# A change to a kernel

A Trainium2 kernel in Tile for eight cores. Each change is traced through the code before it is run; then its result is given, and at the end why.

## The inputs

From the reference program:

~~~python
kernel_name = 'mk_conv_seq_d2_conv_nchw512_956cf8'
~~~

The reference program's inputs, by name, type and shape, before any split over the cores:

~~~text
x: bfloat16 [8, 512, 32, 32]
L0_conv_Wq: bfloat16 [512, 512]
L0_conv_bq: bfloat16 [512]
L0_conv_Wk: bfloat16 [512, 512]
L0_conv_bk: bfloat16 [512]
L0_conv_Wv: bfloat16 [512, 512]
L0_conv_bv: bfloat16 [512]
L0_conv_Wo: bfloat16 [512, 512]
L0_conv_bo: bfloat16 [512]
L0_conv_gamma: bfloat16 [512]
L0_conv_beta: bfloat16 [512]
L1_conv_gamma: bfloat16 [512]
L1_conv_beta: bfloat16 [512]
L1_conv_wq: bfloat16 [512, 512]
L1_conv_bq: bfloat16 [512]
L1_conv_wk: bfloat16 [512, 512]
L1_conv_bk: bfloat16 [512]
L1_conv_wv: bfloat16 [512, 512]
L1_conv_bv: bfloat16 [512]
L1_conv_wp: bfloat16 [512, 512]
L1_conv_bp: bfloat16 [512]
~~~

## The kernel

This version passes the check below.

~~~python
from concourse import bass, mybir
from concourse.kernels.custom_comms.mesh import tile_mesh_allgather_device
from concourse.masks import make_identity
from concourse.replica_groups import get_dma_mask_from_physical, logical_to_physical_core_id
BF = mybir.dt.bfloat16
F32 = mybir.dt.float32
AF = mybir.ActivationFunctionType
ALU = mybir.AluOpType
ENG = mybir.EngineType
AX = mybir.AxisListType
P = 128
C = 512
N = 1024
CC = 4
NH = 8
HD = 64
EPS = 1e-5
SAFE = 64.0
GS = 2
GROUPS = [list(range(8))]
BLOCKS = [(0, 256), (256, 256), (512, 256), (768, 256)]
PIECES = [(0, 0, 4), (1, 0, 4), (2, 0, 2), (2, 2, 4), (3, 0, 1), (3, 1, 2), (3, 2, 3), (3, 3, 4)]
def input_shard_spec():
    return {"x": (("core_a", "core_b", "hbm"), None, None, None)}
def kernel(tc, ins, outs):
    nc = tc.nc
    out_v = outs[0].rearrange("r (a p) h w -> p (r a) (h w)", p=P)
    out_r = outs[0].rearrange("r (a p) h w -> p r a (h w)", p=P)
    x_v = ins["x"][0].rearrange("(a p) h w -> p a (h w)", p=P)
    def nat(name):
        return ins[name].rearrange("(a p) c -> p a c", p=P)
    with (
        tc.sbuf_pool(name="keep", bufs=1) as keep,
        tc.sbuf_pool(name="small", bufs=4) as small,
        tc.psum_pool(name="pss", bufs=3) as pss,
        tc.psum_pool(name="psm", bufs=2) as psm,
        tc.manual_schedule(engines={ENG.PE, ENG.Activation}),
    ):
        def s_tile():
            return pss.tile([P, 2, 512], F32, name="s")
        def m_tile(shape, dt=F32):
            return psm.tile(shape, dt, name="m", tag="m")
        xs = keep.tile([P, CC, N], BF, name="xs")
        qT = [keep.tile([P, N], BF, name=f"qT{p}") for p in range(4)]
        kT = [keep.tile([P, N], BF, name=f"kT{p}") for p in range(4)]
        V = keep.tile([P, 8, NH, HD + 1], BF, name="V")
        WoT = keep.tile([P, CC, C], BF, name="WoT")
        MT = keep.tile([P, CC, C], BF, name="MT")
        WpT = keep.tile([P, CC, C], BF, name="WpT")
        x1 = keep.tile([P, CC, N], BF, name="x1")
        cols = keep.tile([P, 40], F32, name="cols")
        colsb = keep.tile([P, 40], BF, name="colsb")
        idn = keep.tile([P, P], BF, name="idn")
        onesc = keep.tile([P, P], BF, name="onesc")
        ones = keep.tile([P, P], BF, name="ones")
        gmat = keep.tile([P, P], F32, name="gmat")
        nhalf = keep.tile([P, CC], F32, name="nhalf")
        hmat = keep.tile([P, P], F32, name="hmat")
        onesf = keep.tile([P, P], F32, name="onesf")
        idnf = keep.tile([P, P], F32, name="idnf")
        okc = keep.tile([P, 4], F32, name="okc")
        bq2 = keep.tile([P, CC], F32, name="bq2")
        bv2 = keep.tile([P, CC], F32, name="bv2")
        bv2b = keep.tile([P, CC], BF, name="bv2b")
        bo2 = keep.tile([P, CC], F32, name="bo2")
        u1 = keep.tile([P, CC], F32, name="u1")
        bp2 = keep.tile([P, CC], F32, name="bp2")
        A1 = keep.tile([P, CC], F32, name="A1")
        B1 = keep.tile([P, CC], F32, name="B1")
        VEC = ["L0_conv_gamma", "L0_conv_beta", "L0_conv_bq", "L0_conv_bv", "L0_conv_bo", "L1_conv_gamma", "L1_conv_beta", "L1_conv_bq", "L1_conv_bv", "L1_conv_bp"]
        ix = {n: i * 4 for i, n in enumerate(VEC)}
        def col(name, a):
            return cols[:, ix[name] + a: ix[name] + a + 1]
        def colb(name, a):
            return colsb[:, ix[name] + a: ix[name] + a + 1]
        def gn_affine(pool, gps):
            gam = cols[:, ix["L1_conv_gamma"]:ix["L1_conv_gamma"] + 4].unsqueeze(2)
            bet = cols[:, ix["L1_conv_beta"]:ix["L1_conv_beta"] + 4].unsqueeze(2)
            gs = pool.tile([P, CC, 2], F32, name="gs")
            nc.vector.tensor_copy(gs[:], gps[:])
            gv = pool.tile([P, CC, 1], F32, name="gv")
            m3 = pool.tile([P, CC, 1], F32, name="m3")
            nc.vector.tensor_tensor(m3[:], gs[:, :, 0:1], gs[:, :, 0:1], ALU.mult)
            nc.vector.scalar_tensor_tensor(gv[:], gs[:, :, 1:2], EPS, m3[:], op0=ALU.add, op1=ALU.subtract)
            nc.gpsimd.tensor_tensor(gv[:], gv[:], nhalf[:].unsqueeze(2), ALU.pow)
            nc.vector.scalar_tensor_tensor(m3[:], gs[:, :, 0:1], -1.0, gam, op0=ALU.mult, op1=ALU.mult)
            nc.vector.tensor_tensor(A1[:].unsqueeze(2), gv[:], gam, ALU.mult)
            nc.vector.tensor_tensor(m3[:], m3[:], gv[:], ALU.mult)
            nc.vector.tensor_tensor(B1[:].unsqueeze(2), m3[:], bet, ALU.add)
        with tc.sbuf_pool(name="l0", bufs=1) as l0, tc.sbuf_pool(name="ptp", bufs=4) as ptp:
            WqT = l0.tile([P, CC, C], BF, name="WqT")
            WkT = l0.tile([P, CC, C], BF, name="WkT")
            WvT = l0.tile([P, CC, C], BF, name="WvT")
            wv1 = l0.tile([P, CC, C], BF, name="wv1")
            wp1T = l0.tile([P, CC, C], BF, name="wp1T")
            wq1 = l0.tile([P, CC, C], BF, name="wq1")
            wk1 = l0.tile([P, CC, C], BF, name="wk1")
            xn = l0.tile([P, CC, N], BF, name="xn")
            o_sb = [l0.tile([P, 8, P], BF, name=f"o{p}") for p in range(4)]
            oT = [l0.tile([P, N], BF, name=f"oT{p}") for p in range(4)]
            vta = l0.tile([12, P], BF, name="vta")
            vtb = l0.tile([28, P], BF, name="vtb")
            def vec_load(i):
                t, j = (vta, i) if i < 3 else (vtb, i - 3)
                nc.sync.dma_start(out=t[4 * j:4 * j + 4, :], in_=ins[VEC[i]].rearrange("(a p) -> a p", p=P))
            for c in range(CC):
                nc.sync.dma_start(out=xs[:, c, :], in_=x_v[:, c, :])
            for i in range(3):
                vec_load(i)
            nc.sync.dma_start(out=wq1[:], in_=nat("L1_conv_wq"))
            nc.sync.dma_start(out=wk1[:], in_=nat("L1_conv_wk"))
            nc.sync.dma_start_transpose(out=WqT[:], in_=ins["L0_conv_Wq"][:, :])
            nc.sync.dma_start_transpose(out=WkT[:], in_=ins["L0_conv_Wk"][:, :])
            nc.sync.dma_start_transpose(out=WvT[:], in_=ins["L0_conv_Wv"][:, :])
            for i in range(3, len(VEC)):
                vec_load(i)
            nc.sync.dma_start_transpose(out=WoT[:], in_=ins["L0_conv_Wo"][:, :])
            nc.sync.dma_start_transpose(out=wp1T[:], in_=ins["L1_conv_wp"][:, :])
            nc.sync.dma_start(out=wv1[:], in_=nat("L1_conv_wv"))
            nc.vector.memset(onesc[:], 1.0 / C)
            warm = l0.tile([P, 512], BF, name="warm")
            nc.vector.memset(warm[:], 0.0)
            nc.vector.memset(ones[:], 1.0)
            nc.vector.memset(nhalf[:], -0.5)
            epst = l0.tile([P, 1], F32, name="epst")
            nc.vector.memset(epst[:], EPS)
            lnw = l0.tile([P, 1], F32, name="lnw")
            nc.scalar.activation(lnw[:], epst[:], AF.Ln)
            def warm_pe(k):
                w = s_tile()
                for i in range(k):
                    nc.tensor.matmul(w[:, i % 2, :], onesc[:], warm[:], start=True, stop=True)
            make_identity(nc, idn[:])
            nc.vector.memset(gmat[:], 1.0 / 16)
            g3 = gmat[:].rearrange("p (g i) -> p g i", i=16)
            nc.gpsimd.affine_select(out=g3, in_=g3, compare_op=ALU.is_ge, fill=0.0, base=0,
                                    pattern=[[-16, 8], [0, 16]], channel_multiplier=1)
            nc.gpsimd.affine_select(out=g3, in_=g3, compare_op=ALU.is_ge, fill=0.0, base=15,
                                    pattern=[[16, 8], [0, 16]], channel_multiplier=-1)
            nc.vector.memset(hmat[:], 0.0)
            nc.vector.memset(onesf[:], 1.0)
            nc.gpsimd.tensor_copy(idnf[:], idn[:])
            for j in range(2):
                nc.vector.memset(hmat[j * HD:(j + 1) * HD, j * HD:(j + 1) * HD], HD ** -0.5)
            nc.vector.memset(V[:, :, :, HD:HD + 1], 1.0)
            sq = l0.tile([P, CC, N], BF, name="sq")
            warm_pe(6)
            mean_ps, ex2_ps = s_tile(), s_tile()
            for c in range(CC):
                nc.vector.tensor_tensor(sq[:, c, :], xs[:, c, :], xs[:, c, :], ALU.mult)
            def stat_mm(ps, src, c):
                for h in range(2):
                    nc.tensor.matmul(ps[:, h, :], onesc[:], src[:, c, h * 512:(h + 1) * 512],
                                     start=(c == 0), stop=(c == CC - 1))
            for ps, src, c in ((mean_ps, xs, 0), (ex2_ps, sq, 0), (mean_ps, xs, 1), (mean_ps, xs, 2), (ex2_ps, sq, 1),
                               (mean_ps, xs, 3), (ex2_ps, sq, 2), (ex2_ps, sq, 3)):
                stat_mm(ps, src, c)
            def vec_cols(t, o, n):
                m = m_tile([P, n], BF)
                nc.tensor.transpose(m[:], t[:], idn[0:n, 0:n])
                nc.vector.tensor_copy(cols[:, o:o + n], m[:])
                nc.vector.tensor_copy(colsb[:, o:o + n], m[:])
            vec_cols(vta, 0, 12)
            warm_pe(6)
            mean = l0.tile([P, N], BF, name="mean")
            msq = l0.tile([P, 2, 512], F32, name="msq")
            var = [l0.tile([P, 512], F32, name=f"var{h}") for h in range(2)]
            rstd = [l0.tile([P, 512], BF, name=f"rstd{h}") for h in range(2)]
            for h in range(2):
                nc.scalar.activation(msq[:, h, :], mean_ps[:, h, :], AF.Square)
            for h in range(2):
                nc.scalar.copy(mean[:, h * 512:(h + 1) * 512], mean_ps[:, h, :])
            for h in range(2):
                nc.vector.scalar_tensor_tensor(var[h][:], ex2_ps[:, h, :], 0.0, msq[:, h, :],
                                               op0=ALU.max, op1=ALU.subtract)
                nc.vector.tensor_scalar(var[h][:], var[h][:], 0.0, None, op0=ALU.max)
            for h in range(2):
                nc.scalar.activation(var[h][:], var[h][:], AF.Ln, bias=epst[:])
            for h in range(2):
                nc.scalar.activation(rstd[h][:], var[h][:], AF.Exp, scale=-0.5)
            for h in range(2):
                sl = slice(h * 512, (h + 1) * 512)
                for c in range(CC):
                    (nc.vector, nc.gpsimd)[h].tensor_tensor(xn[:, c, sl], xs[:, c, sl], mean[:, sl], ALU.subtract)
                    nc.vector.tensor_scalar(xn[:, c, sl], xn[:, c, sl], col("L0_conv_gamma", c), None, op0=ALU.mult)
                for c in range(CC):
                    nc.vector.tensor_tensor(xn[:, c, sl], xn[:, c, sl], rstd[h][:], ALU.mult)
            gm = {}
            kS = sq
            def qk_quantum(p, which, h):
                w, dst = ((WqT, qT), (WkT, kT))[which]
                m = m_tile([P, 512])
                for c in range(CC):
                    nc.tensor.matmul(m[:], w[:, c, p * P:(p + 1) * P], xn[:, c, h * 512:(h + 1) * 512],
                                     start=(c == 0), stop=(c == CC - 1))
                if p == 0 and which == 0:
                    nc.scalar.activation(dst[p][:, h * 512:(h + 1) * 512], m[:], AF.Identity, bias=bq2[:, p:p + 1])
                elif p == 0:
                    nc.scalar.copy(dst[p][:, h * 512:(h + 1) * 512], m[:])
                elif which == 0:
                    nc.vector.tensor_scalar(dst[p][:, h * 512:(h + 1) * 512], m[:], bq2[:, p:p + 1], None, op0=ALU.add)
                else:
                    nc.vector.tensor_copy(dst[p][:, h * 512:(h + 1) * 512], m[:])
                if h == 0:
                    gm[p, which] = small.tile([P, 2], F32, name=f"gm{which}")
                nc.vector.tensor_reduce(gm[p, which][:, h:h + 1], dst[p][:, h * 512:(h + 1) * 512], axis=AX.X,
                                        op=ALU.max, apply_absolute_value=True)
            def guard(p):
                gq, gk = gm[p, 0], gm[p, 1]
                mq = small.tile([P, 1], F32, name="mq")
                nc.vector.tensor_tensor(mq[:], gq[:, 0:1], gq[:, 1:2], ALU.max)
                prod = small.tile([P, 1], F32, name="prod")
                nc.vector.tensor_scalar(prod[:], gk[:, 0:1], gk[:, 1:2], mq[:], op0=ALU.max, op1=ALU.mult)
                m = m_tile([P, 1])
                nc.tensor.matmul(m[:], hmat[:], prod[:], start=True, stop=True)
                nc.vector.tensor_scalar(okc[:, p:p + 1], m[:], SAFE, None, op0=ALU.is_le)
                for h in range(2):
                    nc.vector.tensor_scalar(kS[:, p, h * 512:(h + 1) * 512], kT[p][:, h * 512:(h + 1) * 512],
                                            okc[:, p:p + 1], None, op0=ALU.mult)
            def v_quantum(nt):
                m = m_tile([P, 512])
                for c in range(CC):
                    nc.tensor.matmul(m[:], xn[:, c, nt * P:(nt + 1) * P], WvT[:, c, :],
                                     start=(c == 0), stop=(c == CC - 1))
                nc.vector.tensor_copy(V[:, nt, :, 0:HD], m[:].rearrange("p (h d) -> p h d", d=HD))
            PT = {}
            def s_unit_mm(p, h, kt):
                s = s_tile()
                for j in range(2):
                    nc.tensor.matmul(s[:, j, :], kS[j * HD:(j + 1) * HD, p, kt * P:(kt + 1) * P],
                                     qT[p][j * HD:(j + 1) * HD, h * 512:(h + 1) * 512], start=True, stop=True)
                return s
            def s_unit_exp(s, p, h, kt):
                if (p, h) not in PT:
                    PT[p, h] = ptp.tile([P, 8, 2, 512], BF, name="PT")
                nc.scalar.activation(PT[p, h][:, kt, :, :], s[:], AF.Exp, scale=HD ** -0.5)
            def pv_quantum(p, h, j):
                m = m_tile([P, 4, HD + 1])
                for qt in range(4):
                    for kt in range(8):
                        nc.tensor.matmul(m[:, qt, :], PT[p, h][:, kt, j, qt * P:(qt + 1) * P],
                                         V[:, kt, 2 * p + j, :], start=(kt == 0), stop=(kt == 7))
                rd = small.tile([P, 4, 1], F32, name="rd")
                nc.vector.reciprocal(rd[:], m[:, :, HD:HD + 1])
                nc.vector.tensor_tensor(o_sb[p][:, h * 4:(h + 1) * 4, j * HD:(j + 1) * HD], m[:, :, 0:HD],
                                        rd[:].to_broadcast([P, 4, HD]), ALU.mult)
            def t_quantum(p, h):
                m = m_tile([P, 4, P], BF)
                for qt in range(4):
                    nc.tensor.transpose(m[:, qt, :], o_sb[p][:, h * 4 + qt, :], idn[:])
                nc.vector.tensor_copy(oT[p][:, h * 512:(h + 1) * 512], m[:].rearrange("p a b -> p (a b)"))
            def fold2(dst, lhs, rhs, c0):
                m = s_tile()
                for i in range(2):
                    c = c0 + i
                    for a in range(CC):
                        nc.tensor.matmul(m[:, i, :], lhs[:, a, c * P:(c + 1) * P], rhs[:, a, :],
                                         start=(a == 0), stop=(a == CC - 1))
                nc.scalar.copy(dst[:, c0:c0 + 2, :], m[:])
            def bias_fold(dst, w, vec, add):
                m = m_tile([P, CC])
                for oc in range(CC):
                    for a in range(CC):
                        nc.tensor.matmul(m[:, oc:oc + 1], w[:, a, oc * P:(oc + 1) * P],
                                         vec[:, a:a + 1] if isinstance(vec, bass.AP) else colb(vec, a),
                                         start=(a == 0), stop=(a == CC - 1))
                if add is None:
                    nc.vector.tensor_copy(dst[:], m[:])
                else:
                    nc.vector.tensor_tensor(dst[:], m[:], cols[:, ix[add]:ix[add] + 4], ALU.add)
            def qk_fill(p):
                return [lambda p=p, w=w, h=h: qk_quantum(p, w, h) for h in range(2) for w in range(2)]
            def v_fill(lo, hi):
                return [lambda nt=nt: v_quantum(nt) for nt in range(lo, hi)]
            def pv_fill(p, h):
                return [lambda p=p, h=h, j=j: pv_quantum(p, h, j) for j in range(2)]
            def t_fill(p, h):
                return [lambda p=p, h=h: t_quantum(p, h)]
            fold2(MT, wq1, wk1, 0)
            bias_fold(bq2, WqT, "L0_conv_beta", "L0_conv_bq")
            qk_quantum(0, 0, 0)
            qk_quantum(0, 1, 0)
            v_quantum(0)
            qk_quantum(0, 1, 1)
            qk_quantum(0, 0, 1)
            for nt in range(1, 4):
                v_quantum(nt)
            guard(0)
            v_quantum(4)
            fills = []
            def at(pos, f):
                fills.append((pos, f))
            def gd(p):
                return lambda: guard(p)
            f = qk_fill(1)
            v = v_fill(5, 8)
            c = pv_fill(0, 0)
            for pos, q in ((2, v[0]), (4, f[0]), (4, f[1]), (6, f[2]), (8, f[3]), (8, v[1]), (10, v[2]), (12, c[0]),
                           (12, gd(1)), (14, c[1]), (16, lambda: vec_cols(vtb, 12, 28))):
                at(pos, q)
            for p in (1, 2):
                f, b_, c = qk_fill(p + 1), pv_fill(p - 1, 1), pv_fill(p, 0)
                for pos, q in ((2, t_fill(p - 1, 0)[0]), (2, f[0]), (4, b_[0]), (4, f[1]), (6, f[2]), (8, f[3]), (8, b_[1]),
                               (10, c[0]), (12, t_fill(p - 1, 1)[0]), (12, gd(p + 1)), (14 if p == 1 else 18, c[1])):
                    at(16 * p + pos, q)
            bfold = [lambda: (bias_fold(bv2, WvT, "L0_conv_beta", "L0_conv_bv"),
                              nc.vector.tensor_copy(bv2b[:], bv2[:])),
                     lambda: bias_fold(bo2, WoT, bv2b[:], "L0_conv_bo")]
            wo0 = [lambda oc=oc: wo_quantum(oc, 0) for oc in range(CC)]
            b_, c = pv_fill(2, 1), pv_fill(3, 0)
            for pos, q in ((52, b_[0]), (52, t_fill(2, 0)[0]), (54, b_[1]), (56, bfold[0]), (56, t_fill(2, 1)[0]),
                           (58, c[0]), (58, bfold[1]), (60, c[1]), (62, t_fill(3, 0)[0]), (62, wo0[0]),
                           (64, wo0[1]), (64, wo0[2]), (64, wo0[3])):
                at(pos, q)
            stats = l0.tile([P, CC, 2, 6], F32, name="stats")
            def wo_quantum(oc, h):
                m = m_tile([P, 512])
                for p in range(4):
                    nc.tensor.matmul(m[:], WoT[:, p, oc * P:(oc + 1) * P], oT[p][:, h * 512:(h + 1) * 512],
                                     start=(p == 0), stop=(p == 3))
                sl = slice(h * 512, (h + 1) * 512)
                nc.vector.scalar_tensor_tensor(x1[:, oc, sl], m[:], bo2[:, oc:oc + 1], xs[:, oc, sl],
                                               op0=ALU.add, op1=ALU.add)
                nc.vector.bn_stats(stats[:, oc, h, :], x1[:, oc, sl])
            units = [(p, h, kt) for p in range(4) for h in range(2) for kt in range(8)]
            done = 0
            for g in range(0, 64, GS):
                grp = units[g:g + GS]
                ss = [s_unit_mm(*u) for u in grp]
                for sg, u in zip(ss, grp):
                    s_unit_exp(sg, *u)
                while done < len(fills) and fills[done][0] <= min(g + GS, 64):
                    fills[done][1]()
                    done += 1
            assert done == len(fills)
            for j in range(2):
                pv_quantum(3, 1, j)
            fold2(MT, wq1, wk1, 2)
            t_quantum(3, 1)
            for oc in range(CC):
                wo_quantum(oc, 1)
            mv = l0.tile([P, CC, 2], F32, name="mv")
            for oc in range(CC):
                nc.vector.bn_aggr(mv[:, oc, :], stats[:, oc, :, :])
            m2 = l0.tile([P, CC, 1], F32, name="m2")
            nc.vector.tensor_tensor(m2[:], mv[:, :, 0:1], mv[:, :, 0:1], ALU.mult)
            nc.vector.tensor_tensor(mv[:, :, 1:2], mv[:, :, 1:2], m2[:], ALU.add)
            fold2(WpT, wv1, wp1T, 0)
            gps = m_tile([P, CC, 2])
            nc.tensor.matmul(gps[:].rearrange("p a b -> p (a b)"), gmat[:], mv[:].rearrange("p a b -> p (a b)"),
                             start=True, stop=True)
            fold2(WpT, wv1, wp1T, 2)
            bias_fold(u1, wk1, "L1_conv_bq", None)
            bias_fold(bp2, wp1T, "L1_conv_bv", "L1_conv_bp")
            gn_affine(l0, gps)
        with (
            tc.sbuf_pool(name="l1", bufs=1, reuse_waits="tile") as l1,
            tc.sbuf_pool(name="l1b", bufs=2, reuse_waits="tile") as l1b,
        ):
            h1 = [l1.tile([P, N], BF, name=f"h1_{c}") for c in range(CC)]
            q1 = [l1.tile([P, N], BF, name=f"q1_{c}") for c in range(CC)]
            v1 = l1.tile([P, 8, C], BF, name="v1")
            sc1 = l1.tile([P, 1], F32, name="sc1")
            sq1 = l1.tile([P, 2, CC, N], BF, name="sq1")
            xr = l1.tile([P, CC, N], BF, name="xr")
            P1 = [l1.tile([P, 8, nb], BF, name=f"P1_{b}") for b, (n0, nb) in enumerate(BLOCKS)]
            ob = [l1.tile([P, hi - lo, BLOCKS[b][1]], BF, name=f"ob_{i}") for i, (b, lo, hi) in enumerate(PIECES)]
            gath = [l1.tile([P, 7, hi - lo, BLOCKS[b][1]], BF, name=f"ga_{i}") for i, (b, lo, hi) in enumerate(PIECES)]
            def make_h1():
                for h in range(2):
                    sl = slice(h * 512, (h + 1) * 512)
                    for c in range(CC):
                        if c % 2 == 0:
                            nc.vector.tensor_scalar(h1[c][:, sl], x1[:, c, sl], A1[:, c:c + 1], B1[:, c:c + 1],
                                                    op0=ALU.mult, op1=ALU.add)
                        else:
                            nc.scalar.activation(h1[c][:, sl], x1[:, c, sl], AF.Identity,
                                                 scale=A1[:, c:c + 1], bias=B1[:, c:c + 1])
            make_h1()
            def q1_quantum(oc, h):
                m = m_tile([P, 512])
                for c in range(CC):
                    nc.tensor.matmul(m[:], MT[:, c, oc * P:(oc + 1) * P], h1[c][:, h * 512:(h + 1) * 512],
                                     start=(c == 0), stop=(c == CC - 1))
                nc.vector.tensor_scalar(q1[oc][:, h * 512:(h + 1) * 512], m[:], u1[:, oc:oc + 1], None, op0=ALU.add)
            def v1_quantum(nt):
                m = m_tile([P, 512])
                for c in range(CC):
                    nc.tensor.matmul(m[:], h1[c][:, nt * P:(nt + 1) * P], WpT[:, c, :],
                                     start=(c == 0), stop=(c == CC - 1))
                nc.scalar.copy(v1[:, nt, :], m[:])
            def make_q1():
                for h in range(2):
                    for oc in range(CC):
                        q1_quantum(oc, h)
                for c in range(CC):
                    nc.vector.tensor_scalar(xr[:, c, :], x1[:, c, :], bp2[:, c:c + 1], None, op0=ALU.add)
            make_q1()
            def s1_unit(b, u):
                n0, nb = BLOCKS[b]
                per = 512 // nb
                s = s_tile()
                for i in range(2 * per):
                    mt = u * 2 * per + i
                    for c in range(CC):
                        nc.tensor.matmul(s[:, i // per, (i % per) * nb:(i % per + 1) * nb],
                                         h1[c][:, mt * P:(mt + 1) * P], q1[c][:, n0:n0 + nb],
                                         start=(c == 0), stop=(c == CC - 1))
                nc.scalar.activation(
                    P1[b][:, u * 2 * per:(u + 1) * 2 * per, :].rearrange("p a n -> p (a n)"),
                    s[:].rearrange("p a n -> p (a n)"), AF.Exp, scale=sc1[:])
            rds = {}
            def den1(b):
                n0, nb = BLOCKS[b]
                d = m_tile([P, nb])
                if b < nblk - 1:
                    t4 = l1b.tile([P, 4, nb], BF, name="t4")
                    nc.vector.tensor_tensor(t4[:], P1[b][:, 0:4, :], P1[b][:, 4:8, :], ALU.add)
                    t2 = l1b.tile([P, 2, nb], BF, name="t2")
                    nc.vector.tensor_tensor(t2[:], t4[:, 0:2, :], t4[:, 2:4, :], ALU.add)
                    t1 = l1b.tile([P, 1, nb], BF, name="t1")
                    nc.vector.tensor_tensor(t1[:], t2[:, 0:1, :], t2[:, 1:2, :], ALU.add)
                    nc.tensor.matmul(d[:], ones[:], t1[:, 0, :], start=True, stop=True)
                else:
                    for mt in range(8):
                        nc.tensor.matmul(d[:], ones[:], P1[b][:, mt, :], start=(mt == 0), stop=(mt == 7))
                rds[b] = l1b.tile([P, nb], F32, name="rden")
                nc.vector.reciprocal(rds[b][:], d[:])
            def pv1(b, oc, npo):
                n0, nb = BLOCKS[b]
                m = m_tile([P, npo, nb])
                for i in range(npo):
                    for mt in range(8):
                        nc.tensor.matmul(m[:, i, :], v1[:, mt, (oc + i) * P:(oc + i + 1) * P], P1[b][:, mt, :],
                                         start=(mt == 0), stop=(mt == 7))
                t = l1b.tile([P, npo, nb], BF, name="t")
                nc.vector.tensor_tensor(t[:], m[:], rds[b][:].unsqueeze(1).to_broadcast([P, npo, nb]), ALU.mult)
                i, lo = next((i, lo) for i, (pb, lo, hi) in enumerate(PIECES) if pb == b and lo <= oc < hi)
                nc.vector.tensor_tensor(ob[i][:, oc - lo:oc - lo + npo, :], t[:], xr[:, oc:oc + npo, n0:n0 + nb], ALU.add)
            nblk = len(BLOCKS)
            nu = [8 * nb // 1024 for _, nb in BLOCKS]
            for i, src in enumerate((h1, q1)):
                for c in range(CC):
                    nc.scalar.activation(sq1[:, i, c, :], src[c][:], AF.Square)
            for nt in range(4):
                v1_quantum(nt)
            nrm = m_tile([P, 2, 8])
            for i in range(2):
                for nt in range(8):
                    for c in range(CC):
                        nc.tensor.matmul(nrm[:, i, nt:nt + 1], sq1[:, i, c, nt * P:(nt + 1) * P], ones[:, 0:1],
                                         start=(c == 0), stop=(c == CC - 1))
            nmax = l1.tile([P, 2], F32, name="nmax")
            nc.vector.tensor_reduce(nmax[:], nrm[:], axis=AX.X, op=ALU.max)
            gmax = l1.tile([1, 2], F32, name="gmax")
            v1_quantum(4)
            ntr = m_tile([1, 2, P])
            for i in range(2):
                nc.tensor.transpose(ntr[:, i, :], nmax[:, i:i + 1], idnf[:])
            okps = m_tile([1, 4])
            nc.tensor.matmul(okps[:], onesf[:, 0:1], okc[:], start=True, stop=True)
            nc.vector.tensor_reduce(gmax[:], ntr[:], axis=AX.X, op=ALU.max)
            okall = l1.tile([1, 5], F32, name="okall")
            nc.vector.tensor_scalar(gmax[:], gmax[:], 1e15, None, op0=ALU.min)
            nc.vector.tensor_scalar(gmax[:, 0:1], gmax[:, 0:1], gmax[:, 1:2], None, op0=ALU.mult)
            nc.vector.tensor_scalar(okall[:, 4:5], gmax[:, 0:1], SAFE * SAFE * C, None, op0=ALU.is_le)
            for nt in range(5, 7):
                v1_quantum(nt)
            okb = m_tile([P, 1])
            nc.tensor.matmul(okb[:], onesf[0:1, :], okall[:, 4:5], start=True, stop=True)
            nc.vector.tensor_scalar(sc1[:], okb[:], C ** -0.5, None, op0=ALU.mult)
            v1_quantum(7)
            nc.vector.tensor_scalar(okall[:, 0:4], okps[:], P - 0.5, None, op0=ALU.is_ge)
            okm = l1.tile([1, 1], F32, name="okm")
            nc.vector.tensor_reduce(okm[:], okall[:], axis=AX.X, op=ALU.min)
            okr = l1.tile([1, 8, 1], F32, name="okr")
            tile_mesh_allgather_device(tc, okr[:], okm[:], "R p f -> S p R f", replica_groups=GROUPS)
            nc.vector.tensor_reduce(okm[:], okr[:].rearrange("p r f -> p (r f)"), axis=AX.X, op=ALU.min)
            oki = l1.tile([1, 1], mybir.dt.int32, name="oki")
            nc.vector.tensor_copy(oki[:], okm[:])
            all_safe = nc.values_load(oki[0:1, 0:1], min_val=0, max_val=1)
            s1_unit(0, 0)
            s1_unit(0, 1)
            for b in range(nblk):
                if b + 1 < nblk:
                    s1_unit(b + 1, 0)
                    den1(b)
                    pv1(b, 0, 2)
                    s1_unit(b + 1, 1)
                    pv1(b, 2, 2)
                else:
                    den1(b)
                    for oc in range(CC):
                        pv1(b, oc, 1)
            with tc.collective(replica_groups=GROUPS, shared_outs=[g[:] for g in gath], sems=len(PIECES)) as cc:
                for arm in tc.SwitchCoreId([ENG.Pool, ENG.SP], n=128):
                    rank = arm.logical % 8
                    base = arm.logical - rank
                    if rank == 0:
                        cc.wait_entry_barrier(synchronizes=[g[:] for g in gath])
                        inc = sum(bin(get_dma_mask_from_physical(logical_to_physical_core_id(base + r), arm.pa.phys)).count("1")
                                  for r in range(1, 8))
                        for i, (b, lo, hi) in enumerate(PIECES):
                            n0, nb = BLOCKS[b]
                            cc.wait_inc(cc.sems[i], inc, acquire=[gath[i][:]])
                            nc.sync.dma_start(out=out_v[:, lo:hi, n0:n0 + nb], in_=ob[i][:])
                            if hi - lo == CC:
                                nc.sync.dma_start(out=out_v[:, 4:32, n0:n0 + nb],
                                                  in_=gath[i][:].rearrange("p r a n -> p (r a) n"))
                            else:
                                for a in range(lo, hi):
                                    nc.sync.dma_start(out=out_r[:, 1:8, a, n0:n0 + nb], in_=gath[i][:, :, a - lo, :])
                    else:
                        dst = logical_to_physical_core_id(base)
                        mask = get_dma_mask_from_physical(arm.pa.phys, dst)
                        for i in range(len(PIECES)):
                            cc.remote_dma(gath[i][:, rank - 1, :, :], ob[i][:], remote_sem=cc.sems[i],
                                          pid=dst % 8, routing_id=arm.pa.rid, dma_engine_mask=mask)
            with tc.If(all_safe == 0):
                with tc.sbuf_pool(name="slow", bufs=2) as sl2:
                    o2 = sq1[:, 0, :, :].rearrange("p a (t d) -> p a t d", d=P)
                    every = sq1[:, 1, :, :].rearrange("p a n -> p (a n)").rearrange("p (r f) -> p r f", r=8)
                    def softmax_T(s, scale):
                        mx = sl2.tile([P, 1], F32, name="mx")
                        nc.vector.tensor_reduce(mx[:], s[:].rearrange("p a n -> p (a n)"), axis=AX.X, op=ALU.max)
                        nc.vector.tensor_scalar(mx[:], mx[:], -scale, None, op0=ALU.mult)
                        e = sl2.tile([P, N], BF, name="e")
                        nc.scalar.activation(e[:], s[:].rearrange("p a n -> p (a n)"), AF.Exp, scale=scale, bias=mx[:])
                        m = m_tile([P, 8, P], BF)
                        for kt in range(8):
                            nc.tensor.transpose(m[:, kt, :], e[:, kt * P:(kt + 1) * P], idn[:])
                        pt = sl2.tile([P, 8, P], BF, name="pt")
                        nc.vector.tensor_copy(pt[:], m[:])
                        return pt
                    for p in range(4):
                        for j in range(2):
                            for qt in range(8):
                                s = s_tile()
                                for h in range(2):
                                    nc.tensor.matmul(s[:, h, :], qT[p][j * HD:(j + 1) * HD, qt * P:(qt + 1) * P],
                                                     kT[p][j * HD:(j + 1) * HD, h * 512:(h + 1) * 512],
                                                     start=True, stop=True)
                                pt = softmax_T(s, HD ** -0.5)
                                m = m_tile([P, HD + 1])
                                for kt in range(8):
                                    nc.tensor.matmul(m[:], pt[:, kt, :], V[:, kt, 2 * p + j, :],
                                                     start=(kt == 0), stop=(kt == 7))
                                rd = sl2.tile([P, 1], F32, name="srd")
                                nc.vector.reciprocal(rd[:], m[:, HD:HD + 1])
                                nc.vector.tensor_scalar(o2[:, p, qt, j * HD:(j + 1) * HD], m[:, 0:HD], rd[:], None,
                                                        op0=ALU.mult)
                    for p in range(4):
                        m = m_tile([P, 8, P], BF)
                        for qt in range(8):
                            nc.tensor.transpose(m[:, qt, :], o2[:, p, qt, :], idn[:])
                        nc.vector.tensor_copy(q1[p][:], m[:].rearrange("p a b -> p (a b)"))
                    st2 = sl2.tile([P, CC, 2, 6], F32, name="st2")
                    mv2 = sl2.tile([P, CC, 2], F32, name="mv2")
                    for oc in range(CC):
                        for h in range(2):
                            sl = slice(h * 512, (h + 1) * 512)
                            m = m_tile([P, 512])
                            for p in range(4):
                                nc.tensor.matmul(m[:], WoT[:, p, oc * P:(oc + 1) * P], q1[p][:, sl],
                                                 start=(p == 0), stop=(p == 3))
                            nc.vector.scalar_tensor_tensor(x1[:, oc, sl], m[:], bo2[:, oc:oc + 1], xs[:, oc, sl],
                                                           op0=ALU.add, op1=ALU.add)
                            nc.vector.bn_stats(st2[:, oc, h, :], x1[:, oc, sl])
                        nc.vector.bn_aggr(mv2[:, oc, :], st2[:, oc, :, :])
                    m4 = sl2.tile([P, CC, 1], F32, name="m4")
                    nc.vector.tensor_tensor(m4[:], mv2[:, :, 0:1], mv2[:, :, 0:1], ALU.mult)
                    nc.vector.tensor_tensor(mv2[:, :, 1:2], mv2[:, :, 1:2], m4[:], ALU.add)
                    gps2 = m_tile([P, CC, 2])
                    nc.tensor.matmul(gps2[:].rearrange("p a b -> p (a b)"), gmat[:],
                                     mv2[:].rearrange("p a b -> p (a b)"), start=True, stop=True)
                    gn_affine(sl2, gps2)
                    make_h1()
                    make_q1()
                    for nt in range(8):
                        v1_quantum(nt)
                    for qt in range(8):
                        qs = slice(qt * P, (qt + 1) * P)
                        s = s_tile()
                        for h in range(2):
                            for c in range(CC):
                                nc.tensor.matmul(s[:, h, :], q1[c][:, qs], h1[c][:, h * 512:(h + 1) * 512],
                                                 start=(c == 0), stop=(c == CC - 1))
                        pt = softmax_T(s, C ** -0.5)
                        d = m_tile([P, P])
                        for mt in range(8):
                            nc.tensor.matmul(d[:], ones[:], pt[:, mt, :], start=(mt == 0), stop=(mt == 7))
                        rd = sl2.tile([P, P], F32, name="srd1")
                        nc.vector.reciprocal(rd[:], d[:])
                        for oc in range(CC):
                            m = m_tile([P, P])
                            for mt in range(8):
                                nc.tensor.matmul(m[:], v1[:, mt, oc * P:(oc + 1) * P], pt[:, mt, :],
                                                 start=(mt == 0), stop=(mt == 7))
                            t = sl2.tile([P, P], BF, name="st")
                            nc.vector.tensor_tensor(t[:], m[:], rd[:], ALU.mult)
                            nc.vector.tensor_tensor(xr[:, oc, qs], t[:], xr[:, oc, qs], ALU.add)
                    for q8 in range(8):
                        qs = slice(q8 * P, (q8 + 1) * P)
                        mine = sl2.tile([P, 512], BF, name="mine")
                        nc.vector.tensor_copy(mine[:].rearrange("p (a n) -> p a n", a=CC), xr[:, :, qs])
                        tile_mesh_allgather_device(tc, every, mine[:], "R p f -> S p R f", replica_groups=GROUPS)
                        nc.sync.dma_start(out=out_v[:, :, qs], in_=every.rearrange("p r (a n) -> p (r a) n", a=CC))
~~~

## The check

Each version is built for the chip and then run in the instruction-level simulator with its race detector on. The run must end, and the outputs must be finite and agree with the reference within bounds. A version can fail by a data race, a semaphore race, a deadlock, NaN or inf, wrong values, a read of memory that it has not written, or a refusal by the build. The simulator fills memory that was never written with NaN and refuses most reads of bytes that still belong to an earlier tile. Tile gives a tile its slot at its first write; tiles of one tag take their slots in the order in which the code first writes them, while other ready work may be reordered; a deadlock over slots is found when the kernel is built. The race detector takes semaphore waits and drains, with what follows from them, as order. Queue order serves between TensorE's matmuls and transposes, except in the row-tile case below; on another engine it does not order a compute instruction's write after an earlier compute instruction's read, whatever the distance. It also counts as data races, when nothing orders them, two engines on one PSUM bank and 32-partition quadrant, reads included; two matmuls from different row tiles of one tiling mode into one bank and quadrant; and two Pool instructions in which different Q7 cores both read or both write the same 16 partitions, the cores being counted from each operand's start partition. A wait on an engine's compute instruction covers its earlier compute instructions. Most reads of SBUF or PSUM bytes last written under another tensor's name are refused, padding included.

## Change 1, to the kernel above

~~~diff
--- before.py
+++ after.py
@@ -1,3 +1,4 @@
+from contextlib import ExitStack
 from concourse import bass, mybir
 from concourse.kernels.custom_comms.mesh import tile_mesh_allgather_device
 from concourse.masks import make_identity
@@ -107,7 +108,7 @@
                 nc.sync.dma_start(out=xs[:, c, :], in_=x_v[:, c, :])
             for i in range(3):
                 vec_load(i)
-            nc.sync.dma_start(out=wq1[:], in_=nat("L1_conv_wq"))
+            nc.sync.dma_start(out=wq1[:, :, 0:256], in_=nat("L1_conv_wq")[:, :, 0:256])
             nc.sync.dma_start(out=wk1[:], in_=nat("L1_conv_wk"))
             nc.sync.dma_start_transpose(out=WqT[:], in_=ins["L0_conv_Wq"][:, :])
             nc.sync.dma_start_transpose(out=WkT[:], in_=ins["L0_conv_Wk"][:, :])
@@ -117,6 +118,7 @@
             nc.sync.dma_start_transpose(out=WoT[:], in_=ins["L0_conv_Wo"][:, :])
             nc.sync.dma_start_transpose(out=wp1T[:], in_=ins["L1_conv_wp"][:, :])
             nc.sync.dma_start(out=wv1[:], in_=nat("L1_conv_wv"))
+            nc.sync.dma_start(out=wq1[:, :, 256:512], in_=nat("L1_conv_wq")[:, :, 256:512])
             nc.vector.memset(onesc[:], 1.0 / C)
             warm = l0.tile([P, 512], BF, name="warm")
             nc.vector.memset(warm[:], 0.0)
@@ -178,13 +180,14 @@
                 nc.scalar.activation(var[h][:], var[h][:], AF.Ln, bias=epst[:])
             for h in range(2):
                 nc.scalar.activation(rstd[h][:], var[h][:], AF.Exp, scale=-0.5)
-            for h in range(2):
+            def normalise(h):
                 sl = slice(h * 512, (h + 1) * 512)
                 for c in range(CC):
                     (nc.vector, nc.gpsimd)[h].tensor_tensor(xn[:, c, sl], xs[:, c, sl], mean[:, sl], ALU.subtract)
                     nc.vector.tensor_scalar(xn[:, c, sl], xn[:, c, sl], col("L0_conv_gamma", c), None, op0=ALU.mult)
                 for c in range(CC):
                     nc.vector.tensor_tensor(xn[:, c, sl], xn[:, c, sl], rstd[h][:], ALU.mult)
+            normalise(0)
             gm = {}
             kS = sq
             def qk_quantum(p, which, h):
@@ -222,7 +225,8 @@
                 for c in range(CC):
                     nc.tensor.matmul(m[:], xn[:, c, nt * P:(nt + 1) * P], WvT[:, c, :],
                                      start=(c == 0), stop=(c == CC - 1))
-                nc.vector.tensor_copy(V[:, nt, :, 0:HD], m[:].rearrange("p (h d) -> p h d", d=HD))
+                (nc.scalar.copy if nt < 5 else nc.vector.tensor_copy)(V[:, nt, :, 0:HD],
+                                                                      m[:].rearrange("p (h d) -> p h d", d=HD))
             PT = {}
             def s_unit_mm(p, h, kt):
                 s = s_tile()
@@ -278,6 +282,7 @@
                 return [lambda p=p, h=h: t_quantum(p, h)]
             fold2(MT, wq1, wk1, 0)
             bias_fold(bq2, WqT, "L0_conv_beta", "L0_conv_bq")
+            normalise(1)
             qk_quantum(0, 0, 0)
             qk_quantum(0, 1, 0)
             v_quantum(0)
@@ -292,25 +297,24 @@
                 fills.append((pos, f))
             def gd(p):
                 return lambda: guard(p)
-            f = qk_fill(1)
-            v = v_fill(5, 8)
-            c = pv_fill(0, 0)
-            for pos, q in ((2, v[0]), (4, f[0]), (4, f[1]), (6, f[2]), (8, f[3]), (8, v[1]), (10, v[2]), (12, c[0]),
-                           (12, gd(1)), (14, c[1]), (16, lambda: vec_cols(vtb, 12, 28))):
-                at(pos, q)
-            for p in (1, 2):
-                f, b_, c = qk_fill(p + 1), pv_fill(p - 1, 1), pv_fill(p, 0)
-                for pos, q in ((2, t_fill(p - 1, 0)[0]), (2, f[0]), (4, b_[0]), (4, f[1]), (6, f[2]), (8, f[3]), (8, b_[1]),
-                               (10, c[0]), (12, t_fill(p - 1, 1)[0]), (12, gd(p + 1)), (14 if p == 1 else 18, c[1])):
-                    at(16 * p + pos, q)
             bfold = [lambda: (bias_fold(bv2, WvT, "L0_conv_beta", "L0_conv_bv"),
                               nc.vector.tensor_copy(bv2b[:], bv2[:])),
                      lambda: bias_fold(bo2, WoT, bv2b[:], "L0_conv_bo")]
             wo0 = [lambda oc=oc: wo_quantum(oc, 0) for oc in range(CC)]
-            b_, c = pv_fill(2, 1), pv_fill(3, 0)
-            for pos, q in ((52, b_[0]), (52, t_fill(2, 0)[0]), (54, b_[1]), (56, bfold[0]), (56, t_fill(2, 1)[0]),
-                           (58, c[0]), (58, bfold[1]), (60, c[1]), (62, t_fill(3, 0)[0]), (62, wo0[0]),
-                           (64, wo0[1]), (64, wo0[2]), (64, wo0[3])):
+            v = v_fill(5, 8)
+            f = [None] + [qk_fill(p) for p in (1, 2, 3)]
+            pv = [[pv_fill(p, h) for h in range(2)] for p in range(4)]
+            t = [[t_fill(p, h)[0] for h in range(2)] for p in range(4)]
+            for pos, q in (
+                    (2, f[1][0]), (4, f[1][1]), (6, f[1][2]), (8, f[1][3]), (10, v[0]), (12, gd(1)), (14, v[1]),
+                    (16, v[2]),
+                    (18, f[2][0]), (18, lambda: vec_cols(vtb, 12, 28)), (20, f[2][1]), (22, pv[0][0][0]), (24, f[2][2]), (24, pv[0][0][1]), (26, f[2][3]),
+                    (28, t[0][0]), (28, pv[0][1][0]), (30, gd(2)), (32, pv[0][1][1]),
+                    (34, f[3][0]), (34, t[0][1]), (36, f[3][1]), (38, pv[1][0][0]), (40, f[3][2]), (40, pv[1][0][1]),
+                    (42, f[3][3]), (44, t[1][0]), (44, pv[1][1][0]), (46, gd(3)), (48, pv[1][1][1]),
+                    (50, pv[2][0][0]), (50, t[1][1]), (52, pv[2][0][1]), (54, pv[2][1][0]), (54, t[2][0]),
+                    (56, pv[2][1][1]), (58, bfold[0]), (58, t[2][1]), (58, pv[3][0][0]), (60, pv[3][0][1]),
+                    (62, bfold[1]), (62, t[3][0]), (62, wo0[0]), (64, wo0[1]), (64, wo0[2]), (64, wo0[3])):
                 at(pos, q)
             stats = l0.tile([P, CC, 2, 6], F32, name="stats")
             def wo_quantum(oc, h):
@@ -356,6 +360,7 @@
         with (
             tc.sbuf_pool(name="l1", bufs=1, reuse_waits="tile") as l1,
             tc.sbuf_pool(name="l1b", bufs=2, reuse_waits="tile") as l1b,
+            ExitStack() as coll,
         ):
             h1 = [l1.tile([P, N], BF, name=f"h1_{c}") for c in range(CC)]
             q1 = [l1.tile([P, N], BF, name=f"q1_{c}") for c in range(CC)]
@@ -388,7 +393,7 @@
                 for c in range(CC):
                     nc.tensor.matmul(m[:], h1[c][:, nt * P:(nt + 1) * P], WpT[:, c, :],
                                      start=(c == 0), stop=(c == CC - 1))
-                nc.scalar.copy(v1[:, nt, :], m[:])
+                (nc.vector.tensor_copy if nt < 3 else nc.scalar.copy)(v1[:, nt, :], m[:])
             def make_q1():
                 for h in range(2):
                     for oc in range(CC):
@@ -439,13 +444,13 @@
                 nc.vector.tensor_tensor(ob[i][:, oc - lo:oc - lo + npo, :], t[:], xr[:, oc:oc + npo, n0:n0 + nb], ALU.add)
             nblk = len(BLOCKS)
             nu = [8 * nb // 1024 for _, nb in BLOCKS]
-            for i, src in enumerate((h1, q1)):
-                for c in range(CC):
-                    nc.scalar.activation(sq1[:, i, c, :], src[c][:], AF.Square)
-            for nt in range(4):
+            for c in range(CC):
+                nc.gpsimd.tensor_tensor(sq1[:, 0, c, :], h1[c][:], h1[c][:], ALU.mult)
+                nc.scalar.activation(sq1[:, 1, c, :], q1[c][:], AF.Square)
+            for nt in range(3):
                 v1_quantum(nt)
             nrm = m_tile([P, 2, 8])
-            for i in range(2):
+            for i in (1, 0):
                 for nt in range(8):
                     for c in range(CC):
                         nc.tensor.matmul(nrm[:, i, nt:nt + 1], sq1[:, i, c, nt * P:(nt + 1) * P], ones[:, 0:1],
@@ -453,34 +458,38 @@
             nmax = l1.tile([P, 2], F32, name="nmax")
             nc.vector.tensor_reduce(nmax[:], nrm[:], axis=AX.X, op=ALU.max)
             gmax = l1.tile([1, 2], F32, name="gmax")
-            v1_quantum(4)
+            okall = l1.tile([1, 5], F32, name="okall")
+            v1_quantum(3)
             ntr = m_tile([1, 2, P])
             for i in range(2):
                 nc.tensor.transpose(ntr[:, i, :], nmax[:, i:i + 1], idnf[:])
+            nc.vector.tensor_reduce(gmax[:], ntr[:], axis=AX.X, op=ALU.max)
             okps = m_tile([1, 4])
             nc.tensor.matmul(okps[:], onesf[:, 0:1], okc[:], start=True, stop=True)
-            nc.vector.tensor_reduce(gmax[:], ntr[:], axis=AX.X, op=ALU.max)
-            okall = l1.tile([1, 5], F32, name="okall")
             nc.vector.tensor_scalar(gmax[:], gmax[:], 1e15, None, op0=ALU.min)
             nc.vector.tensor_scalar(gmax[:, 0:1], gmax[:, 0:1], gmax[:, 1:2], None, op0=ALU.mult)
             nc.vector.tensor_scalar(okall[:, 4:5], gmax[:, 0:1], SAFE * SAFE * C, None, op0=ALU.is_le)
-            for nt in range(5, 7):
-                v1_quantum(nt)
+            nc.vector.tensor_scalar(okall[:, 0:4], okps[:], P - 0.5, None, op0=ALU.is_ge)
+            v1_quantum(4)
             okb = m_tile([P, 1])
             nc.tensor.matmul(okb[:], onesf[0:1, :], okall[:, 4:5], start=True, stop=True)
             nc.vector.tensor_scalar(sc1[:], okb[:], C ** -0.5, None, op0=ALU.mult)
-            v1_quantum(7)
-            nc.vector.tensor_scalar(okall[:, 0:4], okps[:], P - 0.5, None, op0=ALU.is_ge)
+            s1_unit(0, 0)
             okm = l1.tile([1, 1], F32, name="okm")
             nc.vector.tensor_reduce(okm[:], okall[:], axis=AX.X, op=ALU.min)
             okr = l1.tile([1, 8, 1], F32, name="okr")
-            tile_mesh_allgather_device(tc, okr[:], okm[:], "R p f -> S p R f", replica_groups=GROUPS)
+            cc = coll.enter_context(tc.collective(replica_groups=GROUPS, sems=len(PIECES) + 1,
+                                                  shared_outs=[okr[:]] + [g[:] for g in gath]))
+            cc.remote_dma_broadcast_einops(okr[:], okm[:], remote_sem=cc.sems[len(PIECES)], repeat="R p f -> S p R f")
+            cc.wait_inc(cc.sems[len(PIECES)], 16, acquire=[okr[:]])
             nc.vector.tensor_reduce(okm[:], okr[:].rearrange("p r f -> p (r f)"), axis=AX.X, op=ALU.min)
             oki = l1.tile([1, 1], mybir.dt.int32, name="oki")
             nc.vector.tensor_copy(oki[:], okm[:])
             all_safe = nc.values_load(oki[0:1, 0:1], min_val=0, max_val=1)
-            s1_unit(0, 0)
+            v1_quantum(5)
             s1_unit(0, 1)
+            v1_quantum(6)
+            v1_quantum(7)
             for b in range(nblk):
                 if b + 1 < nblk:
                     s1_unit(b + 1, 0)
@@ -492,30 +501,29 @@
                     den1(b)
                     for oc in range(CC):
                         pv1(b, oc, 1)
-            with tc.collective(replica_groups=GROUPS, shared_outs=[g[:] for g in gath], sems=len(PIECES)) as cc:
-                for arm in tc.SwitchCoreId([ENG.Pool, ENG.SP], n=128):
-                    rank = arm.logical % 8
-                    base = arm.logical - rank
-                    if rank == 0:
-                        cc.wait_entry_barrier(synchronizes=[g[:] for g in gath])
-                        inc = sum(bin(get_dma_mask_from_physical(logical_to_physical_core_id(base + r), arm.pa.phys)).count("1")
-                                  for r in range(1, 8))
-                        for i, (b, lo, hi) in enumerate(PIECES):
-                            n0, nb = BLOCKS[b]
-                            cc.wait_inc(cc.sems[i], inc, acquire=[gath[i][:]])
-                            nc.sync.dma_start(out=out_v[:, lo:hi, n0:n0 + nb], in_=ob[i][:])
-                            if hi - lo == CC:
-                                nc.sync.dma_start(out=out_v[:, 4:32, n0:n0 + nb],
-                                                  in_=gath[i][:].rearrange("p r a n -> p (r a) n"))
-                            else:
-                                for a in range(lo, hi):
-                                    nc.sync.dma_start(out=out_r[:, 1:8, a, n0:n0 + nb], in_=gath[i][:, :, a - lo, :])
-                    else:
-                        dst = logical_to_physical_core_id(base)
-                        mask = get_dma_mask_from_physical(arm.pa.phys, dst)
-                        for i in range(len(PIECES)):
-                            cc.remote_dma(gath[i][:, rank - 1, :, :], ob[i][:], remote_sem=cc.sems[i],
-                                          pid=dst % 8, routing_id=arm.pa.rid, dma_engine_mask=mask)
+            for arm in tc.SwitchCoreId([ENG.Pool, ENG.SP], n=128):
+                rank = arm.logical % 8
+                base = arm.logical - rank
+                if rank == 0:
+                    inc = sum(bin(get_dma_mask_from_physical(logical_to_physical_core_id(base + r), arm.pa.phys)).count("1")
+                              for r in range(1, 8))
+                    for i, (b, lo, hi) in enumerate(PIECES):
+                        n0, nb = BLOCKS[b]
+                        cc.wait_inc(cc.sems[i], inc, acquire=[gath[i][:]])
+                        nc.sync.dma_start(out=out_v[:, lo:hi, n0:n0 + nb], in_=ob[i][:])
+                        if hi - lo == CC:
+                            nc.sync.dma_start(out=out_v[:, 4:32, n0:n0 + nb],
+                                              in_=gath[i][:].rearrange("p r a n -> p (r a) n"))
+                        else:
+                            for a in range(lo, hi):
+                                nc.sync.dma_start(out=out_r[:, 1:8, a, n0:n0 + nb], in_=gath[i][:, :, a - lo, :])
+                else:
+                    dst = logical_to_physical_core_id(base)
+                    mask = get_dma_mask_from_physical(arm.pa.phys, dst)
+                    for i in range(len(PIECES)):
+                        cc.remote_dma(gath[i][:, rank - 1, :, :], ob[i][:], remote_sem=cc.sems[i],
+                                      pid=dst % 8, routing_id=arm.pa.rid, dma_engine_mask=mask)
+            coll.close()
             with tc.If(all_safe == 0):
                 with tc.sbuf_pool(name="slow", bufs=2) as sl2:
                     o2 = sq1[:, 0, :, :].rearrange("p a (t d) -> p a t d", d=P)
~~~

### Trace

1. Hunks in order.
   - `ExitStack` is imported.
   - `wq1` is loaded in two column halves, the second after `wv1`.
   - Normalisation becomes `normalise(h)`. Half 0 runs in place, half 1 after `bias_fold(bq2, ...)`.
   - `v_quantum` evacuates on ScalarE for nt < 5.
   - The `fills` table is rewritten (tags PT, m, gm, rd).
   - `ExitStack` `coll` joins the l1 block.
   - `v1_quantum` evacuates on VectorE for nt < 3.
   - The h1 squares go to GpSimd, and the `nrm` column order becomes (1, 0).
   - `okall`, `okps` and `s1_unit(0, 0)` move.
   - The small allgather and the gather share one collective: 9 semaphores, shared outputs `okr` plus eight `gath`.
   - Rank 0's `wait_entry_barrier` is removed, and `coll.close()` comes before the `If`.

2. `wq1`. `fold2(MT, wq1, wk1, 0)` reads `lhs[:, a, c * P:(c + 1) * P]` with c = 0, 1, so columns 0..255, the first DMA. The call with c0 = 2 reads 256..511, the second DMA, issued far earlier in the code. All 512 columns are written under the same tile name. Both slices are 256 bf16 columns with matching shapes.

3. `normalise`. Which reads need half 1 of `xn`? `qk_quantum(0, 0, 0)` and `v_quantum(0)` read columns below 512. `qk_quantum(0, 1, 1)` is the first to read 512..1023, and `normalise(1)` stands above it in the code. The fold between needs only `wq1`, `wk1`, `WqT` and `colsb`, which `vec_cols(vta, 0, 12)` wrote. The manual order on PE therefore has no backward dependence.

4. V on ScalarE. The output is SBUF bf16 and the input PSUM fp32 [P, 8, 64], both legal there. Columns 0:64 of each head are disjoint from the ones column at 64. Can the two m slots lock up? ScalarE's order is q, k, V0, k, q, V1, V2, V3, V4, the same as PE's production order. `guard(0)` puts a PE matmul between V3 and V4 that waits on VectorE maxima over `qT`/`kT`, which depend only on earlier ScalarE work. No cycle forms.

5. `fills` order. The consumer takes the list from its head, so positions must not fall: 2, 4, 6, 8, 10, 12, 14, 16, 18, 18, 20, ... 62, 62, 62, 62, 64, 64, 64. They never do, and the assert at 64 holds. Counts: 12 qk, 3 V, 3 guards, 14 pv (the last two run after the loop), 7 t, vec_cols, 2 bfold, 4 wo0.

6. Guards. `f[1]` runs at 2..8 and `gd(1)` at 12; units of p = 1 begin at g = 16. `f[2]` runs at 18..26, `gd(2)` at 30, units from 32. `f[3]` runs at 34..42, `gd(3)` at 46, units from 48. Each `kS` plane is written before its first read.

7. PT ring, four slots. Tile 5, (2,0), is first written at g = 32 and replaces (0,0), whose readers are at 22 and 24. Tile (2,1) at 40 replaces (0,1), read at 28 and 32. Tile (3,0) at 48 replaces (1,0), read at 38 and 40. Tile (3,1) at 56 replaces (1,1), read at 44 and 48. Every release is in program order before the claim.

8. Data for pv. V5, V6 and V7 are at 10, 14, 16, before the first pv at 22. (0,1) ends at 16 and is read from 28; (1,0) ends at 24, read at 38; (2,1) ends at 48, read at 54; (3,0) ends at 56, read at 58. Transposes: t00 at 28 after 22/24; t01 at 34 after 28/32; t11 at 50 after 44/48; t20 at 54 after 50/52; t21 at 58 after 56; t30 at 62 after 60. `bfold[0]` at 58 needs `vec_cols(vtb, 12, 28)` from 18; `bfold[1]` precedes `wo0[0]` at 62. The new name `t` shadows nothing, as `pv1` and `vec_load` bind their own.

9. Squares. GpSimd reads `h1` and writes `sq1`, SBUF only, so its lack of PSUM access is not touched. All operands start at partition 0, so each Q7 core stays on its own 16 partitions. `nrm` takes plane 1 first. Each column is a complete c = 0..3 group before the next opens. The Trainium skill's PSUM page says `first_mm` clears bits and not data, so finished columns survive.

10. Slots around the checks. Of the two m slots: `nrm` A, v1(3) B, `ntr` A, `okps` B, v1(4) A, `okb` B. v1(4) waits for the `gmax` reduce of `ntr`. `okb` waits for `okall[:, 0:4]`, which reads `okps` and is written before it in the code. `okall` is complete before `okm` reduces five columns. `s1_unit(0, 0)` has matmuls needing no `sc1`; its Exp does, and `sc1` follows `okb`, earlier on PE. v1(5), v1(6) and v1(7) all precede `pv1(0, 0, 2)`.

11. Collective. With the removed block goes `cc.wait_entry_barrier(synchronizes=...)` on rank 0. Is rank 0 left without a barrier? In the printed kernel only rank 0 made that call, while ranks 1..7 issued `cc.remote_dma` without one; that suggests the remote call carries the barrier itself. Now every rank issues `remote_dma_broadcast_einops` before the arms. The collective is entered with `okr` and all `gath` declared, so arrival there should vouch for both. Its body is not printed, so this is inferred.

12. Count. `cc.wait_inc(cc.sems[len(PIECES)], 16, ...)` uses index 8 of 9. Two increments per source from eight sources give 16 in total, which fits; the helper's arithmetic is left out. Piece semaphores 0..7 are separate, and `inc` is computed as before, so no increment from one transfer can meet another's wait.

13. Lifetimes. `okr` is read after `acquire=[okr[:]]`, and `ob` by the remote DMAs after `pv1`. `coll.close()` ends the collective before the `If`, whose own allgathers open later. The with-block then finds `coll` empty. No new tile adds space.

14. Forecast. No printed line shows a fault. The riskiest new access is a remote write into rank 0's `gath` without its explicit barrier; `shared_outs=[okr[:]] + [g[:] for g in gath]`, with the broadcast that every core issues first, is the line expected to close it. The residual risk is the literal 16 and that hidden barrier. A pass is expected.

Verdict before the run: it passes the check (chance of passing: 79 in 100).

### Result

The version passed the check.

## Why change 1 passed

A near version read memory that it had not written, or went out of bounds:

~~~text
concourse.bass_interp.WorkerFailure: Worker process crashed during simulation: 1 (exit code 1), 2 (exit code 1), 3 (exit code 1), 4 (exit code 1), 5 (exit code 1), 6 (exit code 1), 7 (exit code 1), 8 (exit code 1)
Worker 1 raised RuntimeError: Attempt to read data for sbuf tensor cols_122 (id: 20) accessed memory that's uninitialized
(The other workers' errors are in this exception's `raised`, and on stderr.)
~~~

From that version to this one:

~~~diff
--- before.py
+++ after.py
@@ -309,5 +309,5 @@
                     (2, f[1][0]), (4, f[1][1]), (6, f[1][2]), (8, f[1][3]), (10, v[0]), (12, gd(1)), (14, v[1]),
                     (16, v[2]),
-                    (18, f[2][0]), (20, f[2][1]), (22, pv[0][0][0]), (24, f[2][2]), (24, pv[0][0][1]), (26, f[2][3]),
+                    (18, f[2][0]), (18, lambda: vec_cols(vtb, 12, 28)), (20, f[2][1]), (22, pv[0][0][0]), (24, f[2][2]), (24, pv[0][0][1]), (26, f[2][3]),
                     (28, t[0][0]), (28, pv[0][1][0]), (30, gd(2)), (32, pv[0][1][1]),
                     (34, f[3][0]), (34, t[0][1]), (36, f[3][1]), (38, pv[1][0][0]), (40, f[3][2]), (40, pv[1][0][1]),
~~~

The easiest place to break was columns 12 to 39 of `cols` and `colsb`. `vec_cols(vta, 0, 12)` fills only columns 0 to 11. The rest hold the vectors of `VEC` from `L0_conv_bv` on, and only `vec_cols(vtb, 12, 28)` writes them.

The change rebuilds the list of fills and keeps that call as `(18, lambda: vec_cols(vtb, 12, 28))`. The first reader is `bfold[0]` at 58, where `bias_fold` adds `cols[:, ix[add]:ix[add] + 4]` for `L0_conv_bv`, columns 12 to 15. The list runs from its head, so the write precedes that read, and also the later reads for `L0_conv_bo`, the `L1` gamma and beta, `u1` and `bp2`.

The near version lacks only that entry. Nothing else writes those columns, and its run stopped on a read of `cols_122` that was uninitialized. The message names the tensor but not the instruction; the `bv2` addition is likely the one. The assert on the length of `fills` cannot notice a missing entry. The rule comes from the check: a version can fail by a read of memory that it has not written, and here the read of `cols` was refused.

The trace in hindsight. The forecast was right. Step 8 decided it: `bfold[0]` at 58 has its columns from `vec_cols` at 18.

Two steps contain false words. Step 3, "needs only `wq1`, `wk1`, `WqT` and `colsb`": `bias_fold(bq2, ...)` also adds `cols[:, 8:12]` for `L0_conv_bq`, written by `vec_cols(vta, 0, 12)`. Step 5, "62, 62, 62, 62": position 62 occurs three times, for `bfold[1]`, `t[3][0]` and `wo0[0]`.

Steps 11 and 12 rested on left-out code, the entry barrier and the helper. The count of 16 agrees with a pushed broadcast in which each of eight senders adds 2. The pass settles both doubts for the simulator only; on a chip they are not run.

To carry over. When a table of deferred calls is rewritten, list every buffer range that an old entry alone wrote and check that the new table still writes it before its first reader.
